# Byte-valued window offsets for the accumulator, and a new order for the softmax weights and the carry factor in each chunk across VectorE, ScalarE and TensorE

A Trainium2 kernel in raw Bass, reviewed for correctness before it was run.

## The reference

~~~python
import numpy as np
import jax
import jax.numpy as jnp
def _softmax(x, axis=-1):
    return jax.nn.softmax(x, axis=axis)
def _gelu(x):
    return jax.nn.gelu(x, approximate=True)
def _silu(x):
    return jax.nn.silu(x)
def _sigmoid(x):
    return jax.nn.sigmoid(x)
def _layernorm(x, axis=-1, eps=1e-05):
    m = jnp.mean(x, axis=axis, keepdims=True)
    v = jnp.var(x, axis=axis, keepdims=True)
    return (x - m) / jnp.sqrt(v + eps)
def _scatter_add(tgt, idx, src, axis=0):
    return tgt.at[idx].add(src)
def _segment_sum(src, seg, n):
    return jax.ops.segment_sum(src, seg, n)
kernel_name = 'mk_gnn_preln_d1_gnn_r8_646952'
def setup_inputs(seed: int=0):
    np.random.seed(seed)
    _w = jnp.asarray
    def _rec_inputs():
        import jax
        import jax.numpy as jnp
        _gk = jax.random.key(seed)
        x = -0.000202 + 1 * jax.random.normal(jax.random.fold_in(_gk, 1), (12500, 64), jnp.float32)
        src = jax.random.randint(jax.random.fold_in(_gk, 2), (200000,), 0, 12500, jnp.int32)
        dst = jax.random.randint(jax.random.fold_in(_gk, 3), (200000,), 0, 12500, jnp.int32)
        _o = jnp.argsort(dst, stable=True)
        src = src[_o]
        dst = dst[_o]
        edge_attr_64 = -8.16379e-05 + 0.999858 * jax.random.normal(jax.random.fold_in(_gk, 12), (200000, 64), jnp.float32)
        return (x, src, dst, edge_attr_64)
    x, src, dst, edge_attr_64 = _rec_inputs()
    def _L0_gnn_setup():
        import jax, jax.numpy as jnp
        import numpy as np
        N_NODES = 12500
        N_EDGES = 200000
        IN_SIZE = 64
        OUT_SIZE = 64
        N_HEADS = 2
        NEG_SLOPE = 0.2
        BN_EPS = 1e-05
        key = jax.random.key(seed)
        ks = jax.random.split(key, 8)
        atom = jax.random.normal(ks[0], (N_NODES, IN_SIZE), dtype=jnp.float32)
        bond = jax.random.normal(ks[1], (N_EDGES, IN_SIZE), dtype=jnp.float32)
        W = jax.random.normal(ks[2], (IN_SIZE, OUT_SIZE * N_HEADS), dtype=jnp.float32) * 0.1
        attn_l = jax.random.normal(ks[3], (N_HEADS, OUT_SIZE), dtype=jnp.float32) * 0.1
        attn_r = jax.random.normal(ks[4], (N_HEADS, OUT_SIZE), dtype=jnp.float32) * 0.1
        bn_gamma = jnp.ones((OUT_SIZE,), dtype=jnp.float32)
        bn_beta = jnp.zeros((OUT_SIZE,), dtype=jnp.float32)
        src = jax.random.randint(ks[5], (N_EDGES,), 0, N_NODES, dtype=jnp.int32)
        dst = jax.random.randint(ks[6], (N_EDGES,), 0, N_NODES, dtype=jnp.int32)
        return {'atom': atom, 'bond': bond, 'W': W, 'attn_l': attn_l, 'attn_r': attn_r, 'bn_gamma': bn_gamma, 'bn_beta': bn_beta, 'src': src, 'dst': dst}
    _L0_gnn_all = _L0_gnn_setup()
    _L0_gnn_in = {k: v for k, v in _L0_gnn_all.items() if k in ('W', 'attn_l', 'attn_r', 'bn_gamma', 'bn_beta')}
    del _L0_gnn_all
    return {'x': x, 'src': src, 'dst': dst, 'edge_attr_64': edge_attr_64, 'L0_gnn_W': _L0_gnn_in['W'], 'L0_gnn_attn_l': _L0_gnn_in['attn_l'], 'L0_gnn_attn_r': _L0_gnn_in['attn_r'], 'L0_gnn_bn_gamma': _L0_gnn_in['bn_gamma'], 'L0_gnn_bn_beta': _L0_gnn_in['bn_beta']}
def reference(x, src, dst, edge_attr_64, L0_gnn_W, L0_gnn_attn_l, L0_gnn_attn_r, L0_gnn_bn_gamma, L0_gnn_bn_beta):
    import jax
    import jax.numpy as jnp
    def _L0_gnn_ref(atom, bond, W, attn_l, attn_r, bn_gamma, bn_beta, src, dst):
        import jax, jax.numpy as jnp
        import numpy as np
        N_NODES = 12500
        N_EDGES = 200000
        IN_SIZE = 64
        OUT_SIZE = 64
        N_HEADS = 2
        NEG_SLOPE = 0.2
        BN_EPS = 1e-05
        N = atom.shape[0]
        H, D = attn_l.shape
        h_edge = ((atom[src] + bond) @ W).reshape(-1, H, D)
        h_node = (atom @ W).reshape(-1, H, D)
        el = jnp.einsum('ehd,hd->eh', h_edge, attn_l)
        er = jnp.einsum('nhd,hd->nh', h_node, attn_r)
        s = el + er[dst]
        s = jnp.where(s > 0, s, NEG_SLOPE * s)
        smax = jax.ops.segment_max(s, dst, num_segments=N)
        ex = jnp.exp(s - smax[dst])
        denom = jax.ops.segment_sum(ex, dst, num_segments=N)
        alpha = ex / denom[dst]
        ft = jax.ops.segment_sum(h_edge * alpha[..., None], dst, num_segments=N)
        h = ft.mean(axis=1)
        mu = h.mean(axis=0)
        var = h.var(axis=0)
        h = (h - mu) / jnp.sqrt(var + BN_EPS) * bn_gamma + bn_beta
        h = jax.nn.relu(h)
        return h
    h = jnp.maximum(_layernorm(x, axis=-1), 0.0)
    x = x + _L0_gnn_ref(h, edge_attr_64, L0_gnn_W, L0_gnn_attn_l, L0_gnn_attn_r, L0_gnn_bn_gamma, L0_gnn_bn_beta, src, dst)
    return x
_drawn_inputs = setup_inputs
def setup_inputs(seed=0):
    import zlib
    import numpy as np
    out = dict(_drawn_inputs(seed))
    spreads = {'L0_gnn_bn_gamma': (1.0, 0.2), 'L0_gnn_bn_beta': (0.0, 0.1)}
    factors = {}
    for name, (base, spread) in spreads.items():
        noise = np.random.default_rng([zlib.crc32(name.encode()), seed]).standard_normal(out[name].shape)
        drawn = base * np.exp(spread * noise) if base else spread * noise
        out[name] = jnp.asarray(drawn.astype(out[name].dtype))
    for name, factor in factors.items():
        out[name] = (out[name] * factor).astype(out[name].dtype)
    return out
~~~

## The kernel before

This version passed the check below.

Parts that the change does not touch are left out, as marked.

~~~python
import concourse.bass as bass
from concourse import mybir
from contextlib import ExitStack
N, E, F, H = 12500, 200000, 64, 2
P = 128
EPP = 2
GROUP = P * EPP
WIN = 32
CG = 16
CT = CG * EPP
NQ = 4
GQ, TQ = CG // NQ, CT // NQ
RAW = 2
LEAD = 5
CHUNK = CG * GROUP
OC = P // CG
NCH = -(-E // CHUNK)
NGR = -(-E // GROUP)
NGP = NCH * CG
RP = 112
RG = NGP // RP
assert RP * RG == NGP
FULL = E // GROUP
TAIL = E - FULL * GROUP
assert FULL + 1 == NGR
FH = F + H
NB4 = 4
NOG = -(-NCH // OC)
OWC = H * OC * NB4
EPAD = NGP * GROUP
NACC = N + WIN
NP_, NB = 125, 100
assert NP_ * NB == N
PS = (0, 112, 125)
EW_ROWS = 12512
F1 = F + 1
BIG = 1.0e37
NEG_SLOPE, LN_EPS, BN_EPS = 0.2, 1e-5, 1e-5
BP = 96
GT = 125
SROW = H + H * (F + 1)
assert E % GT == 0 and N % GT == 0
NR = 2
ZBL = NP_ * NR
NZ = N // ZBL
assert NZ * ZBL == N
LAG = 2
BN6 = 6
PRE = NZ - 6
NH = N // EPP
ROW_BUFS = 4
ROW_FIRST = NCH - 1
BATCH = 16
BATCHES = (3, 2)
ROW_SPAN, ROW_SHARE = 8, 5
COL_G = 12
COL_FIRST = NCH
COL_BUFS = 4
COL_BATCH = 32
COL_BATCHES = (6, 1)
COL_ROUND = sum(COL_BATCHES)
# ... lines 62 to 77 left out
ROW_CHUNKS = [c for c in range(NCH) if row_tiles(c)]
# ... lines 79 to 82 left out
ZIN = NZ - 1
def z_upto(c):
    return max(0, min(c - LAG + 1 + 2 * (c == NCH - 1), ZIN))
def gnn_kernel(nc, x, src, dst, ea, w_l, gb_l, src_l, src_q, src_c, dst_l, dst_pad, dst_n, dst_r, base_l, base_q, base_o, ea_t, out):
    f32, i32, u8 = mybir.dt.float32, mybir.dt.int32, mybir.dt.uint8
    ALU, ACT, AX = mybir.AluOpType, mybir.ActivationFunctionType, mybir.AxisListType
    def view(ap, dims, off=0):
        return bass.AP(ap.tensor, ap.offset + off, [list(ap.ap[0])] + [list(d) for d in dims])
    with ExitStack() as ctx:
        def sb(name, shape, dt=f32):
            return ctx.enter_context(nc.sbuf_tensor(name, shape, dt))
        def sem(name):
            return ctx.enter_context(nc.semaphore(name))
        h_tab = nc.dram_tensor("h_tab", (N, FH), f32, kind="Internal").ap()
        er_tab = nc.dram_tensor("er_tab", ((EW_ROWS + WIN) * H,), f32, kind="Internal").ap()
        hT_tab = nc.dram_tensor("hT_tab", (F, N), f32, kind="Internal").ap()
        state_tab = nc.dram_tensor("state_tab", (N, SROW), f32, kind="Internal").ap()
        acc = sb("acc", [P, H, NACC])
        accf = acc[:, :, :].rearrange("p h n -> p (h n)")
        GS, ES, BS = CT * FH, CT * F1, CG // 2 * GROUP
        XR = GS + ES + BS
        work = sb("work", [P, XR + NZ * NR * F])
        assert XR <= NZ * NR * F and (NCH - 1) % 2 == 0 and EPP * NH == N
        gat = [view(work[:, :], [[CG * FH, EPP], [FH, CG], [1, FH]], i * XR) for i in range(2)]
        edge = [view(work[:, :], [[CG * F1, EPP], [F1, CG], [1, F1]], i * XR + GS) for i in range(2)]
        bt = [view(work[:, :], [[GROUP, CG // 2], [1, GROUP]], i * XR + GS + ES) for i in range(2)]
        xres = view(work[:, :], [[NR * F, NZ], [1, NR * F]], XR)
        zT = view(accf, [[NP_, NZ], [1, NP_]])
        Z_IN = NZ - 5
        HALF = F // H
        CP = P - HALF
        hT_cols = view(acc[CP:P, 0, :], [[NACC, H], [1, N]])
        onehot = sb("onehot", [P, CT, WIN])
        scaled = sb("scaled", [P, CT, H, WIN])
        ohT_i = sb("ohT_i", [P, NB4, GROUP], i32)
        ohT = ohT_i[:, :, :].bitcast(f32)
        srcI = sb("srcI", [P, NCH, EPP, CG], i32)
        rel_i = sb("rel_i", [P, NCH, EPP, CG], i32)
        rel = rel_i[:, :, :, :].bitcast(f32)
        er_run = sb("er_run", [P, NOG, WIN, H])
        er_idx = sb("er_idx", [P, NOG], i32)
        er_all = sb("er_all", [P, NOG * OWC])
# ... lines 125 to 160 left out
        TAILC, HEADC, CONNF, LINKF, CONNB, LINKB = range(6)
# ... lines 162 to 180 left out
        BOTH, MU, AVG, DEV, VAR, STD, SCALE, SHIFT = (slice(a, b) for a, b in ((0, 2), (2, 3), (3, 4), (4, 5), (5, 6), (6, 7),
# ... lines 182 to 184 left out
        GW = GROUP + 1
# ... lines 186 to 214 left out
        CLEAR = [(taken[0], H * NACC), (0, NB * F), (NB * F, 2 * NB * F), (2 * NB * F, taken[0])]
# ... lines 216 to 233 left out
        pt = [ctx.enter_context(nc.psum_tensor(f"pt{i}", [P, 512], f32)) for i in range(2)]
        p_s = ctx.enter_context(nc.psum_tensor("p_s", [P, 512], f32))
        p_m = ctx.enter_context(nc.psum_tensor("p_m", [P, 512], f32))
        p_r = ctx.enter_context(nc.psum_tensor("p_r", [P, 512], f32))
        p_q = ctx.enter_context(nc.psum_tensor("p_q", [P, 512], f32))
        po = [ctx.enter_context(nc.psum_tensor(f"po{i}", [P, 512], f32)) for i in range(2)]
# ... lines 240 to 252 left out
        QS = [(0, 24), (24, 48), (48, 72), (72, 100)]
        TURN = [(0, 2)] + [(b, b + 4) for b in range(2, NZ, 4)]
        assert TURN[-1][1] == NZ
        AFF = [(0, 2), (2, 6), (6, 10), (10, 18), (18, 26), (26, 38), (38, NZ)]
        OUT = [(0, 2), (2, 6), (6, 14), (14, 22), (22, 30), (30, 38), (38, 46), (46, NZ)]
# ... lines 258 to 356 left out
        q_sum = sem("q_sum")
        q_new = sem("q_new")
        q_stored = sem("q_stored")
        q_free = sem("q_free")
        q_state_in = sem("q_state_in")
        q_state_turned = sem("q_state_turned")
        q_state_ok = sem("q_state_ok")
        q_done = sem("q_done")
        r_steps = sem("r_steps")
        r_made = sem("r_made")
        r_ok = sem("r_ok")
        r_turned = sem("r_turned")
        r_kept = sem("r_kept")
        def base_regs(c, g0, g1, which=mybir.EngineType.DVE):
            return list(nc.values_load_multi_w_load_instructions(
                bases[0:1, c * CG + g0:c * CG + g1], engines=[which], min_val=0, max_val=N,
                skip_runtime_bounds_check_because="bases was clamped to [0, N] when it was made")[1])
        def groups_in(c):
            return min(CG, NGR - c * CG)
        def sums_of(c):
            if c < NCH - 1:
                return [(0, 8), (8, CG)]
            return [(g, min(g + 4, groups_in(c))) for g in range(0, groups_in(c), 4)]
        def sum_home(c, g):
            if c < NCH - 1:
                return po[g // 8], (g % 8) * H * WIN
            return (po[0], po[1], pt[1], p_s)[g // 4], (g % 4) * H * WIN
        SUMS = 2 * (NCH - 1) + len(sums_of(NCH - 1))
        def tiles_of(c, k):
            return [(j, g) for g in range(k * GQ, (k + 1) * GQ) for j in range(EPP)
                    if (c * CG + g) * GROUP + j * P < E
                    and (j, g) not in row_tiles(c) + col_tiles(c)]
        def far_regs(c, o0, o1):
            return nc.values_load_multi_w_load_instructions(
                offs[c:c + 1, o0:o1], engines=[mybir.EngineType.SP], min_val=0, max_val=(N - 1) * FH * 4,
                skip_runtime_bounds_check_because="src and dst hold numbers of nodes")[1]
        col_batches = [(c, j, r0) for c in range(NCH) for j, g in col_tiles(c) for r0 in range(0, P, COL_BATCH)]
        assert len(col_batches) <= COL_ROUND * (NCH - COL_FIRST)
        def col_regs(c, o0, o1, which):
            return nc.values_load_multi_w_load_instructions(
                coffs[c:c + 1, o0:o1], engines=[which], min_val=0, max_val=N - 1,
                skip_runtime_bounds_check_because="src and dst hold numbers of nodes")[1]
        h_bytes = h_tab.rearrange("n f -> (n f)").bitcast(u8)
        def gathers_upto(c, k):
            return sum(len(tiles_of(i, k)) for i in range(c % 2, c + 1, 2))
        def if_flag(eng, which):
            eng.wait_ge(flag_ok, 1)
            r = nc.values_load(flag, engines=[which], min_val=0, max_val=1)
# ... lines 405 to 412 left out
        HT = [(i, min(i + 4, NB // EPP)) for i in range(0, NB // EPP, 4)]
        HT_OF = [[n for n, (i, _) in enumerate(HT) if b0 <= i * EPP < b1] for b0, b1 in QS]
# ... lines 415 to 421 left out
        ENG = mybir.EngineType
# ... lines 423 to 425 left out
        def _(sp):
            sp.dma_start(srcI[:, 0:RAW], src_l[:, 0:RAW]).then_inc(src0_in, 16)
            sp.dma_start(srcI[:, RAW:NCH], src_l[:, RAW:NCH]).then_inc(src_in, 16)
            sp.dma_start(drw_i[0:RP], bass.AP(dst_pad.tensor, 1, [[GROUP, RP], [RP * GROUP, RG], [1, GW]])).then_inc(drw_in, 16)
            def load_bond(c):
                if c >= 2:
# ... lines 432 to 441 left out
            load_bond(0)
            sp.dma_start(bases[:, :], base_l.rearrange("(p e) -> p e", p=1)).then_inc(bases_in, 16)
            sp.dma_start(base_b, bass.AP(base_l.tensor, 0, [[0, P], [1, NGP]])).then_inc(base_in, 16)
            for a in range(CG // NB4):
                sp.dma_start(base_4[a * WIN:(a + 1) * WIN].rearrange("p c b -> p (c b)"),
                             bass.AP(base_q.tensor, a * NCH * NB4, [[0, WIN], [1, NCH * NB4]])).then_inc(base_in, 16)
            sp.dma_start(rel_i[:, :], dst_l[:, :]).then_inc(dst_in, 16)
            load_dst(0)
# ... lines 450 to 459 left out
            for p0, p1 in zip(PS, PS[1:]):
                sp.dma_start(er_tab[0:N * H].rearrange("(p b) -> p b", b=NB * H)[p0:p1],
                             er[p0:p1].rearrange("p b h -> p (b h)")).then_inc(ertab_in, 16)
            sp.dma_start(er_tab[N * H:(EW_ROWS + WIN) * H].rearrange("(p e) -> p e", p=1), zrow[:, :]).then_inc(ertab_in, 16)
            sp.wait_ge(hrow_ok, len(QS))
            for p0, p1 in zip(PS, PS[1:]):
# ... lines 466 to 486 left out
            for c in range(1, NCH):
# ... lines 488 to 493 left out
                if c >= ROW_FIRST - 1:
                    sp.wait_ge(p_turned, c)
                    load_rows(c, 1)
            sp.wait_ge(zT_ok, Z_IN)
            sp.dma_start(zT[F:P, 0:Z_IN, :], view(acc[0:F, 1, :], [[NP_, Z_IN], [1, NP_]])).then_inc(z_packed, 16)
            sp.wait_ge(sums_made, 2 * (NCH - 1))
            sp.wait_ge(elh_ok, NQ * NCH)
# ... lines 501 to 503 left out
            with if_flag(sp, ENG.SP):
# ... lines 505 to 507 left out
                with sp.Fori(0, E // GT) as i:
                    sp.wait_ge(q_free, i + 1)
                    for t, sm, a in ((g_src, q_src, src), (g_dst, q_dst, dst)):
                        sp.dma_start(t, a[bass.ds(i * GT, GT)].rearrange("(p o) -> p o", o=1)).then_inc(sm, 16)
                    row = dst[bass.ds(i * GT, GT)]
                    sp.dma_start(g_row_i, row.rearrange("(o e) -> o e", o=1).broadcast_to([GT, GT])).then_inc(q_row, 16)
                    sp.dma_start(g_ea, ea[bass.ds(i * GT, GT), :]).then_inc(q_ea, 16)
                sp.wait_ge(q_free, E // GT + 1)
                with sp.Fori(0, N // GT) as b:
                    sp.wait_ge(q_state_turned, b + 1)
                    sp.dma_start(g_old, state_tab[bass.ds(b * GT, GT), :]).then_inc(q_state_in, 16)
            for i, (b0, b1) in enumerate(OUT):
                sp.wait_ge(y_ok, 1 + [t1 for _, t1 in TURN].index(b1))
# ... lines 521 to 524 left out
        def _(pool):
            nc.gpsimd.iota(part_i[:, :], [[1, 1]], base=0, channel_multiplier=1).then_inc(const_ok, 1)
            nc.gpsimd.memset(ident[:, :], 0.0).then_inc(const_ok, 1)
            nc.gpsimd.iota(iota_i[:, :], [[1, WIN]], base=0, channel_multiplier=0).then_inc(const_ok, 1)
            pool.wait_ge(const_ok, 3)
            nc.gpsimd.affine_select(out=ident[:, :], in_=ident[:, :], compare_op=ALU.not_equal, fill=1.0, base=0,
# ... lines 531 to 536 left out
            def keep_step(c, at):
                if c >= LEAD:
                    keep_step_late(c, at)
                elif c == RAW + 2:
                    if at == 7:
                        pool.wait_ge(sums_made, 2 * (c - 2))
                    elif at == 16:
                        pool.wait_ge(p_turned, c - 1)
                    elif at == 27:
                        pool.wait_ge(p_turned, c)
                elif c == RAW + 1:
                    if at == 4:
                        pool.wait_ge(scores_made, c - 2)
                    elif at == 11:
                        pool.wait_ge(p_turned, c - 2)
                    elif at == 19:
                        pool.wait_ge(sums_made, 2 * (c - 2))
                    elif at == 27:
                        pool.wait_ge(p_turned, c - 1)
                elif c == RAW:
                    if at == 15:
# ... lines 558 to 564 left out
            def keep_step_late(c, at):
# ... lines 566 to 568 left out
                elif at == (13 if last else 17):
                    pool.wait_ge(p_turned, c - (c == LEAD or last))
                elif last and at == 22:
                    pool.wait_ge(sums_made, 2 * c)
# ... lines 573 to 625 left out
        def _(act):
# ... lines 627 to 678 left out
            for a, b in CLEAR[0:3]:
                nc.scalar.activation(accf[0:F1, a:b], view(zero1[0:F1, :], [[0, b - a]]), ACT.Copy).then_inc(acc_zeroed, 1)
            raw_squares(1)
            raw_roots(1)
# ... lines 683 to 685 left out
            for a, b in CLEAR[3:]:
                nc.scalar.activation(accf[0:F1, a:b], view(zero1[0:F1, :], [[0, b - a]]), ACT.Copy).then_inc(acc_zeroed, 1)
            def z_keep(b, turned, kept):
                act.wait_ge(turned, b + 1)
                nc.scalar.activation(zT[:, b, :], z_turned(b), ACT.Copy).then_inc(kept, 1)
            def z_keep_halves(b):
                act.wait_ge(zT_made, b + 1)
                for r in range(NR):
                    kept = nc.scalar.activation(acc[0:F, r, b * NP_:(b + 1) * NP_], z_turned(b)[r * F:(r + 1) * F], ACT.Copy)
                kept.then_inc(zT_ok, 1)
            def load_cols(c):
                b0 = COL_ROUND * (c - COL_FIRST + 2)
                for cc, j, r0 in col_batches[b0:b0 + COL_BATCHES[0]]:
                    n = cols_upto(cc - 1) + j
                    if n >= COL_BUFS:
                        act.wait_ge(cols_read, n - COL_BUFS + 1)
                    for i, r in enumerate(col_regs(cc, j * P + r0, j * P + r0 + COL_BATCH, ENG.Activation), r0):
                        copied = nc.scalar.activation(view(cols[0:HALF, n % COL_BUFS, 0, i:i + 1], [[P, H]]),
                                                      view(acc[CP:P, 0, bass.ds(r, 1)], [[NACC, H]]), ACT.Copy)
                    copied.then_inc(cols_ok, 1)
            def chunk(c):
                if c == NCH - 1:
                    z_keep(NZ - 5, zT_made, zT_ok)
                if c == NCH - 1:
                    z_keep(NZ - 4, zT_made, zT_ok)
                act.wait_ge(open_diff, c + 1)
                if c:
                    act.wait_ge(open_all, c)
                nc.scalar.activation(fexp[:, :], fdif[:, :], ACT.Exp).then_inc(open_exp, 1)
                act.wait_ge(diff_ok, c + 1)
                if c:
                    act.wait_ge(p_turned, c)
                nc.scalar.activation(pT[:, :], sdif[:, :], ACT.Exp).then_inc(p_ok, 1)
                if c < NCH - 1:
                    for b in z_seen(c):
                        z_keep_halves(b)
                if COL_FIRST - 2 <= c < NCH - 2:
                    load_cols(c)
            def root_table():
                act.wait_ge(open_all, NCH)
                nc.scalar.activation(fexp[:, 0:1], ones[0:1, 0:1], ACT.Sqrt).then_inc(root_warm, 1)
            def closing():
                chunk(NCH - 1)
                for b in range(NZ - 3, NZ):
                    if b == NZ - 1:
                        root_table()
                        act.wait_ge(last_read, 1)
                    z_keep(b, zT_made, zT_ok)
# ... lines 734 to 737 left out
            with if_flag(act, ENG.Activation):
                closing()
                with act.Fori(0, E // GT) as i:
                    act.wait_ge(q_diff, i + 1)
                    nc.scalar.activation(g_ex, g_dif, ACT.Exp).then_inc(q_exp, 1)
                act.wait_ge(z_packed, 16)
                for b in range(NZ):
# ... lines 745 to 759 left out
        def _(pe):
            mm = nc.tensor.matmul
            def z_block(b, made, kept):
                before = [a for a in range(b) if z_bank(a) is z_bank(b)]
                if before:
                    pe.wait_ge(kept, before[-1] + 1)
                for r in range(NR):
                    for hd in range(H):
                        c0 = (r * H + hd) * F1
                        m = mm(z_bank(b)[0:NP_, c0:c0 + F1], view(acc[0:F1, hd, 0:1], [[NR, NP_]], b * ZBL + r),
                               wz[:, hd, :], start=True, stop=True)
                m.then_inc(made, 1)
            def z_turn(b, read, turned):
                pe.wait_ge(read, b + 1)
                nc.tensor.transpose(z_turned(b), zn[0:NP_, b % 2].rearrange("p r f -> p (r f)"), ident[0:NP_, 0:NP_]
                                    ).then_inc(turned, 1)
            def er_table():
                for n, (i0, i1) in enumerate(HT):
                    pe.wait_ge(h_ok, 1 + [n in ns for ns in HT_OF].index(True))
                    if n >= 2:
                        pe.wait_ge(hT_ok, n - 1)
# ... lines 781 to 862 left out
            pe.wait_ge(odd_ok, 1)
            mm(odd_ps, ones[0:RP, :], odd_n[0:RP, 0:1], start=True, stop=True).then_inc(odd_sum, 1)
            turn(1, 0)
            turn(1, 1)
# ... lines 867 to 870 left out
            def chunk(c):
                new_z = range(z_upto(c - 1), z_upto(c)) if c >= LAG else range(0)
                if c == NCH - 1:
                    pe.wait_ge(sums_added, 2 * c)
                    z_block(NZ - 4, z_made, zT_ok)
                    z_turn(NZ - 5, z_ok, zT_made)
                far_scores(c)
                for b in z_seen(c) if c < NCH - 1 else [NZ - 4]:
                    z_turn(b, z_ok, zT_made)
                if c == NCH - 1:
                    pe.wait_ge(e_ok, NQ * c + NQ - 1)
                    z_block(NZ - 3, z_made, zT_ok)
                    z_block(NZ - 2, z_made, zT_ok)
                if RAW <= c + 1 < NCH:
                    turn(c + 1, 0)
                    turn(c + 1, 1)
                    bond_scores(c + 1)
                pe.wait_ge(open_exp, c + 1)
                mm(fb_ps, ones[0:1, 0:F1], fexp[:, :], start=True, stop=True).then_inc(open_all, 1)
                pe.wait_ge(p_ok, c + 1)
                for j in range(EPP):
                    m = nc.tensor.transpose(p_e[:, :, j, :], pT[:, j * P:(j + 1) * P], ident[0:R2, 0:R2])
                m.then_inc(p_turned, 1)
                if RAW <= c + 1 < NCH:
                    turn(c + 1, 2)
                if c == NCH - 2:
                    for b in new_z:
                        pe.wait_ge(sums_added, 2 * c)
                        z_block(b, z_made, zT_ok)
                if c == NCH - 1:
                    z_turn(NZ - 3, z_ok, zT_made)
                    pe.wait_ge(zT_ok, NZ - 3)
                pe.wait_ge(e_ok, NQ * (c + 1))
                for i, (g0, g1) in enumerate(sums_of(c)):
                    if g0 == 0 or c == NCH - 1:
                        pe.wait_ge(scaled_ok, c + 1 + i)
                    if c and g0 % 8 == 0:
                        pe.wait_ge(sums_added, 2 * (c - 1) + g0 // 8 + 1)
                    for g in range(g0, g1):
                        bank, w0 = sum_home(c, g)
                        for j in range(EPP):
                            m = mm(bank[0:F1, w0:w0 + H * WIN], edge[c % 2][:, j, g, :],
                                   scaled[:, j * CG + g, :, :].rearrange("p h w -> p (h w)"),
                                   start=(j == 0), stop=(j == EPP - 1))
# ... lines 915 to 935 left out
            with if_flag(pe, ENG.PE):
                closing()
                with pe.Fori(0, E // GT) as i:
                    pe.wait_ge(q_diag, i + 1)
                    mm(p_s[0:GT, 0:H * GT], ones[0:GT, 0:GT], g_diag.rearrange("p h e -> p (h e)"),
                       start=True, stop=True).then_inc(q_scores, 1)
                    pe.wait_ge(q_terms, i + 1)
                    mm(p_m[0:GT, 0:H * F1], g_same, g_u.rearrange("p h f -> p (h f)"),
                       start=True, stop=True).then_inc(q_sum, 1)
                pe.sem_inc(q_state_turned, 1)
                with pe.Fori(0, N // GT) as b:
# ... lines 947 to 959 left out
            mm(p_s[:, 0:2], fold[:, 0, :], col[:, BOTH], start=True, stop=True)
            mm(p_s[:, 2:3], fold[:, 1, :], col[:, 0:1], start=True, stop=True).then_inc(bn_sum, 1)
            for n, (b0, b1) in enumerate(TURN):
                pe.wait_ge(z_normed, 1 + [b0 < a1 for _, a1 in AFF].index(True))
                if n >= len(out_banks):
                    pe.wait_ge(y_ok, n - len(out_banks) + 1)
# ... lines 966 to 970 left out
        def _(dve):
# ... lines 972 to 977 left out
            def also(ins):
                done[1] += 1
                ins.then_inc(done[0], 1)
            def signal(s):
                dve.sem_inc(s, 1)
            step(v.memset(ones[:, :], 1.0))
# ... lines 984 to 1135 left out
            def penalties(c):
# ... lines 1137 to 1146 left out
                dve.wait_ge(drow_free, c + 1)
                step(v.tensor_scalar(pen[:, :], pen[:, :], -BIG, None, ALU.mult))
                step(v.tensor_copy(view(ends[:, CONNF, :], [[(CONNB - CONNF) * R2, 2], [1, 1]]), view(pen[:, :], [[GROUP, 2], [1, 1]])))
            def make_onehot(c):
                step(v.tensor_tensor(onehot[:, :, :], view(iota, [[0, CT], [1, WIN]]),
                                     view(rel[:, c], [[1, CT], [0, WIN]]), ALU.is_equal))
            def make_near(c):
                dve.wait_ge(near_in, 16 * (c + 1))
# ... lines 1155 to 1157 left out
                                view(own[:, :, :], [[CG, NB4], [0, H], [1, CG]]), ALU.mult).then_inc(near_ok, 1)
            dve.wait_ge(offs_in, 16)
            step(v.tensor_scalar(offs[0:NCH, :], offs[0:NCH, :], float(FH * 4), None, ALU.mult))
            signal(offs_ok)
            dve.wait_ge(odd_sum, 1)
            step(v.tensor_scalar(flag_n[:, 0:1], odd_ps[BP:BP + 1], 0.0, None, ALU.is_gt))
            dve.wait_ge(bases_in, 16)
            dve.wait_ge(const_ok, 5)
            step(v.tensor_copy(due[:, 0, :], view(bases, [[CG, NCH - LAG]], LAG * CG)))
            step(v.tensor_copy(due[:, 1, :], due_i))
            step(v.tensor_tensor(due[:, 2, :], due[:, 0, :], due[:, 1, :], ALU.is_lt))
            step(v.tensor_reduce(flag_n[:, 1:2], due[:, 2, :], AX.X, ALU.max))
            step(v.tensor_tensor(flag, flag_n[:, 0:1], flag_n[:, 1:2], ALU.max))
            step(v.tensor_scalar(flag_n[:, 0:1], flag, float(N), None, ALU.mult))
            step(v.tensor_scalar(bases, bases, flag_n[:, 0:1], float(N), ALU.max, ALU.min))
            signal(flag_ok)
            signal(lent_free)
            penalties(0)
            centred(1)
            normalised(1)
            dve.wait_ge(own_turned, 1)
            whole = NCH // OC
            step(v.tensor_copy(er_all[:, 0:whole * OWC], po[0][:, 0:whole * OWC]))
            step(v.tensor_copy(view(er_all[:, :], [[OC * NB4, H], [1, NCH % OC * NB4]], whole * OWC),
                               view(po[0][:, :], [[OC * NB4, H], [1, NCH % OC * NB4]], whole * OWC)))
            make_near(0)
            scored(1)
            for k in range(NQ):
                make_e(1, k)
            dve.wait_ge(ident_ok, 1)
            step(v.tensor_tensor(fold[:, 0, :].rearrange("p (r f) -> p r f", r=NR), view(ident[:, :], [[0, NR], [1, F]]),
                                 view(ident[:, :], [[0, NR], [1, F]], F), ALU.add))
            step(v.tensor_scalar(fold[:, 0, :], fold[:, 0, :], 1.0 / NR, None, ALU.mult))
            step(v.tensor_tensor(fold[:, 1, :], ident[:, :], fold[:, 0, :], ALU.subtract))
            node, t, u = (a[0:NCH, :] for a in (coffs, coffs_t, coffs_u))
            dve.wait_ge(coffs_in, 16)
            step(v.tensor_scalar(t, node, 1311.0, None, ALU.mult))
            step(v.tensor_scalar(t, t, 17, None, ALU.logical_shift_right))
            step(v.scalar_tensor_tensor(node, t, -float(NB), node, ALU.mult, ALU.add))
            step(v.tensor_scalar(u, node, 0.0, None, ALU.is_lt))
            step(v.tensor_tensor(t, t, u, ALU.subtract))
            step(v.scalar_tensor_tensor(node, u, float(NB), node, ALU.mult, ALU.add))
            step(v.tensor_scalar(u, node, 1, None, ALU.bitwise_and))
            step(v.tensor_scalar(node, node, 1, None, ALU.logical_shift_right))
            step(v.scalar_tensor_tensor(t, node, float(NP_), t, ALU.mult, ALU.add))
            step(v.scalar_tensor_tensor(node, u, float(NH), t, ALU.mult, ALU.add))
            signal(coffs_ok)
            def z_block(b, made, read, turned):
                z = z_bank(b)[0:NP_, :]
                n, zb = zw[0:NP_], zn[0:NP_, b % 2]
                dve.wait_ge(made, b + 1)
                step(v.tensor_scalar(rden[0:NP_], view(z, [[H * F1, NR], [F1, H]], F), 1e-30, float(H), ALU.max, ALU.mult))
                step(v.reciprocal(rden[0:NP_], rden[0:NP_]))
                step(v.tensor_tensor(n, view(z, [[H * F1, NR], [F1, H], [1, F]]),
                                     view(rden[0:NP_, 0, :], [[H, NR], [1, H], [0, F]]), ALU.mult))
                if b >= 2:
                    dve.wait_ge(turned, b - 1)
                v.tensor_tensor(zb, n[:, :, 0, :], n[:, :, 1, :], ALU.add).then_inc(read, 1)
            def z_stat(b, kept):
# ... lines 1217 to 1242 left out
            def chunk(c):
# ... lines 1244 to 1249 left out
                else:
# ... lines 1251 to 1254 left out
                    make_onehot(c)
                    base = base_regs(c, 0, 4)
                dve.wait_ge(scores_made, c + 1)
                step(v.tensor_scalar(s_low[:, :], sT_ps, NEG_SLOPE, None, ALU.mult))
                v.tensor_tensor(sL, sT_ps, s_low[:, :], ALU.max).then_inc(scores_ok, 1)
                dve.wait_ge(scores_ok, c + 1)
                also(v.tensor_tensor_scan(fw, pen[:, 0:GROUP], sL, -BIG, ALU.add, ALU.max))
                step(v.tensor_tensor_scan(view(bw, [[-1, GROUP]], GROUP - 1), view(pen[:, :], [[-1, GROUP]], GROUP),
                                          view(sL, [[-1, GROUP]], GROUP - 1), -BIG, ALU.add, ALU.max))
                step(v.tensor_copy(view(ends[:, TAILC, :], [[(HEADC - TAILC) * R2, 2], [1, 1]]),
                                   view(scans[:, :], [[1, 2], [1, 1]], GROUP - 1)))
                step(v.transpose(rows[:, :, :].rearrange("p i r -> p (i r)"), ends[:, :, :].rearrange("p i r -> p (i r)")))
                def rw(i, hd):
                    return rows[0:1, i, hd * CG:(hd + 1) * CG]
                for hd in range(H):
                    also(v.tensor_tensor_scan(tail_in[:, hd, 1:CG + 1], rw(LINKF, hd), rw(TAILC, hd),
                                              tail_in[:, hd, 0:1], ALU.add, ALU.max))
                    (step if hd else also)(v.tensor_tensor_scan(view(head_in[:, hd, :], [[-1, CG]], CG - 1),
                                              view(rw(LINKB, hd), [[-1, CG]], CG - 1),
                                              view(rw(HEADC, hd), [[-1, CG]], CG - 1), -BIG, ALU.add, ALU.max))
                also(v.tensor_tensor(cin, tail_in[:, :, 0:CG],
                                     rows[0:1, CONNF, :].rearrange("p (h g) -> p h g", h=H), ALU.add))
                step(v.tensor_tensor(cout, head_in[:, :, 1:CG + 1],
                                     rows[0:1, CONNB, :].rearrange("p (h g) -> p h g", h=H), ALU.add))
                step(v.tensor_tensor(fmax[:, :, :], cin[:, :, 0:1], head_in[:, :, 0:1], ALU.max))
                step(v.tensor_tensor(fdif[:, :], cin[:, :, 0], fmax[:, :, 0], ALU.subtract))
                signal(open_diff)
                also(v.transpose(cc[:, :, :].rearrange("p i r -> p (i r)"), carry[:, :, :].rearrange("p i r -> p (i r)")))
                step(v.tensor_tensor(mx_ps, fw, bw, ALU.max))
                step(v.scalar_tensor_tensor(mx_ps, pen_first[:, :], cc[:, 0, 0:1], mx_ps, ALU.add, ALU.max))
                step(v.scalar_tensor_tensor(mx[:, :], pen_last[:, :], cc[:, 1, 0:1], mx_ps, ALU.add, ALU.max))
                v.tensor_tensor(sdif[:, :], sL, mx[:, :], ALU.subtract).then_inc(diff_ok, 1)
                if last:
                    z_block(NZ - 3, z_made, z_ok, zT_made)
                else:
                    also(v.tensor_copy(tail_in[:, :, 0:1], tail_in[:, :, CG:CG + 1]))
                    base += base_regs(c, 4, 8)
                if RAW <= c + 1 < NCH:
                    make_e(c + 1, 0)
                if last:
                    z_stat(NZ - 5, zT_ok)
                dve.wait_ge(p_turned, c + 1)
                if c:
                    dve.wait_ge(sums_made, 2 * c)
                if last:
                    for g0, g1 in sums_of(c):
                        for j in range(EPP):
                            t0, n = j * CG + g0, g1 - g0
                            part_ok = v.tensor_tensor(scaled[:, t0:t0 + n, :, :], view(onehot[:, t0:t0 + n, :], [[WIN, n], [0, H], [1, WIN]]),
                                                      view(p_m[:, t0:t0 + 1], [[1, n], [CT, H], [0, WIN]]), ALU.mult)
                        part_ok.then_inc(scaled_ok, 1)
                    z_stat(NZ - 4, zT_ok)
                    z_stat(NZ - 3, zT_ok)
                else:
                    v.tensor_tensor(scaled[:, :, :, :], view(onehot[:, :, :], [[WIN, CT], [0, H], [1, WIN]]),
                                    view(p_m[:, 0:H * CT], [[1, CT], [CT, H], [0, WIN]]), ALU.mult).then_inc(scaled_ok, 1)
                    base += base_regs(c, 8, CG)
                if c + 1 < NCH:
                    make_near(c + 1)
                if c == NCH - 2:
                    dve.wait_ge(scaled_ok, c + 1)
                    make_onehot(c + 1)
                    z_block(NZ - 5, z_made, z_ok, zT_made)
                for b in z_seen(c) if not last else []:
                    z_stat_halves(b)
                if RAW <= c + 1 < NCH - 1:
                    make_e(c + 1, 1)
                if c + 1 < NCH:
                    penalties(c + 1)
                if c == 0:
                    dve.wait_ge(acc_zeroed, len(CLEAR))
                dve.wait_ge(open_all, c + 1)
                at = acc[0:F1, :, bass.ds(base[0], 1)]
                if c:
                    dve.wait_ge(sums_added, 2 * c)
                also(v.tensor_tensor(at, at, fb_ps.unsqueeze(2), ALU.mult))
                for i, (g0, g1) in enumerate(sums_of(c)):
                    dve.wait_ge(sums_made, 2 * c + i + 1)
                    for g in range(g0, g1):
                        at = acc[0:F1, :, bass.ds(base[g], WIN)]
                        bank, w0 = sum_home(c, g)
                        added = v.tensor_tensor(at, at, bank[0:F1, w0:w0 + H * WIN].rearrange("p (h w) -> p h w", h=H),
                                                ALU.add)
                        if i and g == g0:
                            added.wait_op(sums_added, 2 * c + i, "sem-ge")
                        else:
                            added.wait_op(done[0], done[1], "sem-ge")
                        if g + 1 < g1:
                            also(added)
                        else:
                            added.then_inc(sums_added, 1)
                    if i < COL_BATCHES[1] and COL_FIRST - 2 <= c < NCH - 2:
                        load_cols(c, i)
                    if g1 == 8 and RAW <= c + 1 < NCH:
                        make_e(c + 1, 2 if c + 1 < NCH - 1 else 1)
            def closing():
# ... lines 1351 to 1446 left out
            for n, (b0, b1) in enumerate(TURN):
                dve.wait_ge(z_back, n + 1)
                v.scalar_tensor_tensor(xres[0:NP_, b0:b1], view(out_banks[n % len(out_banks)][0:NP_, :],
                                                                [[NR * F, b1 - b0], [1, NR * F]]), 0.0,
                                       xres[0:NP_, b0:b1], ALU.max, ALU.add).then_inc(y_ok, 1)
_INS = ["x", "src", "dst", "edge_attr_64"]
def kernel(**inputs):
# ... lines 1454 to 1488 left out
    for name, given in [(n, inputs[n]) for n in _INS] + list(lay.items()):
        a = _np.ascontiguousarray(given)
        arrays[f"in_{name}"] = a
        args.append(nc.dram_tensor(f"in_{name}", a.shape, _mybir.dt.from_np(a.dtype), kind="ExternalInput").ap())
    args.append(nc.dram_tensor("out_0", (N, F), _mybir.dt.float32, kind="ExternalOutput").ap())
# ... lines 1494 to 1497 left out
~~~

## The change

The window bases are multiplied by four once in the prologue, so that VectorE's register-addressed slices of `acc` need no scaling per instruction. The slices go through a byte view and are cast back to f32. Within each chunk, the edge weights `pT` and their transposes now come before the small carry factor `fexp` and its broadcast matmul. This shortens the path from the scores to `scaled`, and VectorE picks up the carry factor's completion just before it builds `scaled`.

~~~diff
--- before.py
+++ after.py
@@ -97,8 +97,9 @@
         er_tab = nc.dram_tensor("er_tab", ((EW_ROWS + WIN) * H,), f32, kind="Internal").ap()
         hT_tab = nc.dram_tensor("hT_tab", (F, N), f32, kind="Internal").ap()
         state_tab = nc.dram_tensor("state_tab", (N, SROW), f32, kind="Internal").ap()
         acc = sb("acc", [P, H, NACC])
+        acc_bytes = acc[:, :, :].bitcast(u8)
         accf = acc[:, :, :].rearrange("p h n -> p (h n)")
         GS, ES, BS = CT * FH, CT * F1, CG // 2 * GROUP
         XR = GS + ES + BS
         work = sb("work", [P, XR + NZ * NR * F])
@@ -368,10 +369,10 @@
         r_turned = sem("r_turned")
         r_kept = sem("r_kept")
         def base_regs(c, g0, g1, which=mybir.EngineType.DVE):
             return list(nc.values_load_multi_w_load_instructions(
-                bases[0:1, c * CG + g0:c * CG + g1], engines=[which], min_val=0, max_val=N,
-                skip_runtime_bounds_check_because="bases was clamped to [0, N] when it was made")[1])
+                bases[0:1, c * CG + g0:c * CG + g1], engines=[which], min_val=0, max_val=N * 4,
+                skip_runtime_bounds_check_because="bases was clamped to [0, N] and then turned to bytes when it was made")[1])
         def groups_in(c):
             return min(CG, NGR - c * CG)
         def sums_of(c):
             if c < NCH - 1:
@@ -707,16 +708,16 @@
                 if c == NCH - 1:
                     z_keep(NZ - 5, zT_made, zT_ok)
                 if c == NCH - 1:
                     z_keep(NZ - 4, zT_made, zT_ok)
+                act.wait_ge(diff_ok, c + 1)
+                if c:
+                    act.wait_ge(p_turned, c)
+                nc.scalar.activation(pT[:, :], sdif[:, :], ACT.Exp).then_inc(p_ok, 1)
                 act.wait_ge(open_diff, c + 1)
                 if c:
                     act.wait_ge(open_all, c)
                 nc.scalar.activation(fexp[:, :], fdif[:, :], ACT.Exp).then_inc(open_exp, 1)
-                act.wait_ge(diff_ok, c + 1)
-                if c:
-                    act.wait_ge(p_turned, c)
-                nc.scalar.activation(pT[:, :], sdif[:, :], ACT.Exp).then_inc(p_ok, 1)
                 if c < NCH - 1:
                     for b in z_seen(c):
                         z_keep_halves(b)
                 if COL_FIRST - 2 <= c < NCH - 2:
@@ -884,14 +885,14 @@
                 if RAW <= c + 1 < NCH:
                     turn(c + 1, 0)
                     turn(c + 1, 1)
                     bond_scores(c + 1)
-                pe.wait_ge(open_exp, c + 1)
-                mm(fb_ps, ones[0:1, 0:F1], fexp[:, :], start=True, stop=True).then_inc(open_all, 1)
                 pe.wait_ge(p_ok, c + 1)
                 for j in range(EPP):
                     m = nc.tensor.transpose(p_e[:, :, j, :], pT[:, j * P:(j + 1) * P], ident[0:R2, 0:R2])
                 m.then_inc(p_turned, 1)
+                pe.wait_ge(open_exp, c + 1)
+                mm(fb_ps, ones[0:1, 0:F1], fexp[:, :], start=True, stop=True).then_inc(open_all, 1)
                 if RAW <= c + 1 < NCH:
                     turn(c + 1, 2)
                 if c == NCH - 2:
                     for b in new_z:
@@ -1169,8 +1170,9 @@
             step(v.tensor_reduce(flag_n[:, 1:2], due[:, 2, :], AX.X, ALU.max))
             step(v.tensor_tensor(flag, flag_n[:, 0:1], flag_n[:, 1:2], ALU.max))
             step(v.tensor_scalar(flag_n[:, 0:1], flag, float(N), None, ALU.mult))
             step(v.tensor_scalar(bases, bases, flag_n[:, 0:1], float(N), ALU.max, ALU.min))
+            step(v.tensor_scalar(bases, bases, 4.0, None, ALU.mult))
             signal(flag_ok)
             signal(lent_free)
             penalties(0)
             centred(1)
@@ -1275,16 +1277,15 @@
                 also(v.tensor_tensor(cin, tail_in[:, :, 0:CG],
                                      rows[0:1, CONNF, :].rearrange("p (h g) -> p h g", h=H), ALU.add))
                 step(v.tensor_tensor(cout, head_in[:, :, 1:CG + 1],
                                      rows[0:1, CONNB, :].rearrange("p (h g) -> p h g", h=H), ALU.add))
-                step(v.tensor_tensor(fmax[:, :, :], cin[:, :, 0:1], head_in[:, :, 0:1], ALU.max))
-                step(v.tensor_tensor(fdif[:, :], cin[:, :, 0], fmax[:, :, 0], ALU.subtract))
-                signal(open_diff)
                 also(v.transpose(cc[:, :, :].rearrange("p i r -> p (i r)"), carry[:, :, :].rearrange("p i r -> p (i r)")))
                 step(v.tensor_tensor(mx_ps, fw, bw, ALU.max))
                 step(v.scalar_tensor_tensor(mx_ps, pen_first[:, :], cc[:, 0, 0:1], mx_ps, ALU.add, ALU.max))
                 step(v.scalar_tensor_tensor(mx[:, :], pen_last[:, :], cc[:, 1, 0:1], mx_ps, ALU.add, ALU.max))
                 v.tensor_tensor(sdif[:, :], sL, mx[:, :], ALU.subtract).then_inc(diff_ok, 1)
+                step(v.tensor_tensor(fmax[:, :, :], cin[:, :, 0:1], head_in[:, :, 0:1], ALU.max))
+                v.tensor_tensor(fdif[:, :], cin[:, :, 0], fmax[:, :, 0], ALU.subtract).then_inc(open_diff, 1)
                 if last:
                     z_block(NZ - 3, z_made, z_ok, zT_made)
                 else:
                     also(v.tensor_copy(tail_in[:, :, 0:1], tail_in[:, :, CG:CG + 1]))
@@ -1293,8 +1294,9 @@
                     make_e(c + 1, 0)
                 if last:
                     z_stat(NZ - 5, zT_ok)
                 dve.wait_ge(p_turned, c + 1)
+                dve.wait_ge(open_all, c + 1)
                 if c:
                     dve.wait_ge(sums_made, 2 * c)
                 if last:
                     for g0, g1 in sums_of(c):
@@ -1322,17 +1324,16 @@
                 if c + 1 < NCH:
                     penalties(c + 1)
                 if c == 0:
                     dve.wait_ge(acc_zeroed, len(CLEAR))
-                dve.wait_ge(open_all, c + 1)
-                at = acc[0:F1, :, bass.ds(base[0], 1)]
+                at = acc_bytes[0:F1, :, bass.ds(base[0], 4)].bitcast(f32)
                 if c:
                     dve.wait_ge(sums_added, 2 * c)
                 also(v.tensor_tensor(at, at, fb_ps.unsqueeze(2), ALU.mult))
                 for i, (g0, g1) in enumerate(sums_of(c)):
                     dve.wait_ge(sums_made, 2 * c + i + 1)
                     for g in range(g0, g1):
-                        at = acc[0:F1, :, bass.ds(base[g], WIN)]
+                        at = acc_bytes[0:F1, :, bass.ds(base[g], WIN * 4)].bitcast(f32)
                         bank, w0 = sum_home(c, g)
                         added = v.tensor_tensor(at, at, bank[0:F1, w0:w0 + H * WIN].rearrange("p (h w) -> p h w", h=H),
                                                 ALU.add)
                         if i and g == g0:
~~~

## The check

The check is the build for the chip, then a run in the instruction-level simulator with its race detector on. The run must end, and the outputs must be finite and agree with the reference within bounds. The ways it can end:

A. it passes
B. a data race: two accesses to the same memory (SBUF, PSUM or DRAM) that nothing orders, a PSUM bank conflict among them
C. a semaphore race: a wait that different increments can meet, or an increment or clear that is not ordered with a wait and can change what the wait sees
D. deadlock or hang: instructions wait on each other for ever, whether the build finds the cycle, the simulator stops, or the run times out
E. NaN or inf turns up in an output or on the way
F. wrong values: finite, but they differ from the reference by more than the check allows
G. a read of memory that was never written or still holds another tile's data, or an access out of bounds
H. the build refuses the kernel: no space, an operand or instruction that the hardware rules do not allow, or a check of the builder such as low-precision accumulation
I. the chip stops the program with an error

## The review, before the run

**Carry factor on VectorE.** `fmax` and `fdif` now follow `sdif`.
- Their inputs `cin` and `head_in` are complete, because the `cout` line is a `step`.
- Nothing between there and `fdif` writes either input. The `tail_in[:, :, 0:1]` copy comes after and touches neither operand of `fdif`.
- `fdif` no longer counts in `done`. It carries `.then_inc(open_diff, 1)`, so the increment fires when the result has landed.
- The next chunk rewrites `cin`, `fmax` and `fdif`. These writes follow `dve.wait_ge(open_all, c + 1)`. That wait closes the chain `fdif`, `open_diff`, ScalarE `open_exp`, TensorE `open_all`.

**ScalarE buffers.**
- `pT` is rewritten after `p_turned >= c`, and `fexp` after `open_all >= c`. Each wait moved together with its activation.
- `root_table` writes `fexp` only after `open_all >= NCH`, that is 49.

**PSUM `p_e`/`p_m`.** The transposes of chunk c overwrite what VectorE read for `scaled` in chunk c-1. TensorE already waited for `scaled_ok` in that chunk's sums, so they are ordered.

**PSUM `fb_ps`.** This is the place where the swap could bite.
- The matmul used to precede the transposes, so `p_turned` implied that it was done. It now follows them, and `p_turned` no longer covers it.
- If it shares a bank with `p_m`, VectorE's read for `scaled` could collide with it. The added `dve.wait_ge(open_all, c + 1)` before `scaled` closes that.
- The old window for the matmul against VectorE ran from `signal(open_diff)` to the late `open_all` wait, less what `p_turned` covered. The new window starts later and ends at the moved wait, so it adds no VectorE access.
- Against ScalarE, `z_keep_halves` had no wait on this chunk's `open_all` before the change either. No new unordered pair appears.
- Overwriting `fb_ps` after its last read is safe. The multiply is an `also`, and a later `step` waits for it before `fdif` can raise `open_diff`.
- A `start=True` matmul after the transposes clears bits but not data (the Trainium skill, "PSUM — Partial Sum Buffer"). `p_e` therefore keeps its values.

**Deadlock.**
- - VectorE waits for neither exponential between `sdif` and `fdif`.
- ScalarE then runs `pT` and `fexp` in that order, and TensorE consumes them in that order.
- `turn(c + 1, 2)` still follows both. `make_e(c + 1, 0)` still precedes VectorE's waits.
- In the last chunk, the `z_block` and `z_turn` calls that VectorE needs first are issued before the `p_ok` wait.
- Chunk 0 has no back-waits.

**Counts.** `open_diff`, `open_exp`, `open_all`, `diff_ok`, `p_ok` and `p_turned` each rise once per chunk, from one producer each, and are awaited at `c + 1`.

**Byte offsets.**
- `due` copies `bases` before the multiply. `base_b` and `base_4` are separate loads.
- The multiply is a `step` before `signal(flag_ok)` and before any `base_regs` call on VectorE.
- The largest value is 12500 * 4 = 50000. That is exact in fp32 arithmetic and multiplied only once.
- The widest slice ends at 50000 + 128 = 50128, which is NACC * 4 = 12532 * 4, so it is within bounds. The flagged route, where every base is N, reaches the same end.
- Both uses of `base[...]` shown were converted, with sizes 4 and WIN * 4. They cast back to [F1, H, 1] and [F1, H, WIN].
- The byte view's head step of 50128 would not fit a signed 16-bit step. The operand handed to the instruction is f32 again, with step 12532 as before.
- Each start is a multiple of four, which satisfies the fp32 alignment rule in "SBUF — State Buffer".

**Least trust.** `acc_bytes[0:F1, :, bass.ds(base[g], WIN * 4)].bitcast(f32)` deserves the least. It casts a pattern whose offset is a register, and the builder must rescale that offset without demanding a static proof of divisibility. `h_bytes` with byte-valued `far_regs` is a close precedent, but its use is not shown. An unshown consumer of `bases` in elements would also give wrong values. The existing code offers no sign of one.

**Numerics.** The arithmetic on the data is unchanged.

A 86%, B 4%, C 1%, D 2%, E 0.5%, F 2.5%, G 1%, H 2.5%, I 0.5%.

Forecast: A

## The result

The version passed the check.

## An earlier try

An earlier version of this change failed with a data race:

~~~text
PsumBankConflict: PSUM bank conflict (core 0): DVE READ(p_m) and the earlier PE WRITE(p_m) both use PSUM bank 3, partitions 0-31, and nothing orders them: the earlier instruction is PE instruction #208 and engine DVE is only synchronized with PE instructions through #207. Two engines may not access one 2048-byte PSUM bank within the same 32-partition quadrant at the same time, reads included and whether or not their bytes overlap (here partitions 0-64 on PE and 0-127 on DVE): the bank is one single-ported RAM per partition and the hardware does not arbitrate. On trn2 the NEFF runs to completion and NRT reports TRAINIUM_NC_ERROR_TYPE_PSUM_COLLISION (NRT_EXEC_COMPLETED_WITH_ERR, code 1004), a colliding read can return corrupted data and a colliding Activation or DVE write is mostly dropped; measured for every pairing of a PE write, an Activation read or write and a DVE read or write in one block, clean across quadrants and across banks. Order the two with a semaphore wait, or put them on different banks. (neuron-cc's scheduler fences such pairs, in a pass concourse does not run; Tile serializes the accesses to each PSUM bank.)
[cut]
~~~

From that version to this one:

~~~diff
--- before.py
+++ after.py
@@ -1289,18 +1289,19 @@
                     z_block(NZ - 3, z_made, z_ok, zT_made)
                 else:
                     also(v.tensor_copy(tail_in[:, :, 0:1], tail_in[:, :, CG:CG + 1]))
                     base += base_regs(c, 4, 8)
                 if RAW <= c + 1 < NCH:
                     make_e(c + 1, 0)
                 if last:
                     z_stat(NZ - 5, zT_ok)
                 dve.wait_ge(p_turned, c + 1)
+                dve.wait_ge(open_all, c + 1)
                 if c:
                     dve.wait_ge(sums_made, 2 * c)
                 if last:
                     for g0, g1 in sums_of(c):
                         for j in range(EPP):
                             t0, n = j * CG + g0, g1 - g0
                             part_ok = v.tensor_tensor(scaled[:, t0:t0 + n, :, :], view(onehot[:, t0:t0 + n, :], [[WIN, n], [0, H], [1, WIN]]),
                                                       view(p_m[:, t0:t0 + 1], [[1, n], [CT, H], [0, WIN]]), ALU.mult)
                         part_ok.then_inc(scaled_ok, 1)
@@ -1318,19 +1319,18 @@
                     z_block(NZ - 5, z_made, z_ok, zT_made)
                 for b in z_seen(c) if not last else []:
                     z_stat_halves(b)
                 if RAW <= c + 1 < NCH - 1:
                     make_e(c + 1, 1)
                 if c + 1 < NCH:
                     penalties(c + 1)
                 if c == 0:
                     dve.wait_ge(acc_zeroed, len(CLEAR))
-                dve.wait_ge(open_all, c + 1)
                 at = acc_bytes[0:F1, :, bass.ds(base[0], 4)].bitcast(f32)
                 if c:
                     dve.wait_ge(sums_added, 2 * c)
                 also(v.tensor_tensor(at, at, fb_ps.unsqueeze(2), ALU.mult))
                 for i, (g0, g1) in enumerate(sums_of(c)):
                     dve.wait_ge(sums_made, 2 * c + i + 1)
                     for g in range(g0, g1):
                         at = acc_bytes[0:F1, :, bass.ds(base[g], WIN * 4)].bitcast(f32)
                         bank, w0 = sum_home(c, g)
~~~

## Which parts matter

Each of these was run through the same check:

- the change without its part at lines 711 to 718 (from `act.wait_ge(open_diff, c + 1)`) of the kernel before: passed the check
- the change without its part at lines 888 to 894 (from `pe.wait_ge(open_exp, c + 1)`) of the kernel before: passed the check
- the change without its part at lines 1287 to 1297 (from `if last:`) of the kernel before: read memory that it had not written, or went out of bounds ("RuntimeError: Attempt to read data for psum tensor p_m (id: 4) accessed memory that's uninitialized")

## Why

**The bank that `fb_ps` shares with `p_e`.** In TensorE's chunk the transposes now come first. `m.then_inc(p_turned, 1)` is followed by `pe.wait_ge(open_exp, c + 1)` and the matmul into `fb_ps`. `p_turned` therefore says nothing about that matmul.

VectorE's read of `p_m` for `scaled` stands behind `dve.wait_ge(p_turned, c + 1)`. The change adds `dve.wait_ge(open_all, c + 1)` right there. `open_all` is raised by the matmul itself, so the read starts only after TensorE's write to the bank is over.

The earlier try decides this. It differed only in having that wait further down, before the `fb_ps` multiply, and the detector reported a conflict on `p_m`. The TensorE write covered partitions 0-64, which is F1 = 65 rows, the shape of the `fb_ps` matmul. VectorE was synchronized only through the instruction before it, which fits the transpose that raises `p_turned`. Disjoint bytes did not help, since the rule is per bank and quadrant. Moving the one wait up turned the failure into a pass.

**The same wait also covers the multiply.** `also(v.tensor_tensor(at, at, fb_ps.unsqueeze(2), ALU.mult))` comes later in VectorE's order, so the earlier wait still protects it.

In the run without lines 1287 to 1297, counting from the hunk header puts two insertions in that range: the moved `fmax`/`fdif` and the early wait. The two deletions lie outside it. Read that way, `open_diff` is never raised and VectorE has no wait on `open_all`. The multiply then reads a `fb_ps` that no matmul has written. The message, uninitialized `p_m`, agrees with this reading but does not name the instruction.

**The next chunk's transposes.** Of the two TensorE writes into that bank discussed here, they now come first in the trip. Their guard runs from the previous multiply, through VectorE's `done` chain and `sdif`, to `diff_ok`, `p_ok` and `pe.wait_ge(p_ok, c + 1)`.

**The two swaps.** The change passed without the ScalarE swap, and it passed without the TensorE swap. Between `sdif` and `fdif` VectorE waits for neither exponential, so either order on ScalarE or TensorE can finish. Neither swap is needed for correctness. The transposes-first order is what makes the early wait necessary.

**`fdif` and its signal.** `.then_inc(open_diff, 1)` sits on the producing instruction, so ScalarE's `fexp` reads finished data. In ScalarE's `chunk`, `fexp` is rewritten only after `act.wait_ge(open_all, c)`, and its wait moved with it.

**Byte offsets.** The multiply by 4.0 comes after the clamp to N and before `signal(flag_ok)`. The largest base is 12500 * 4 = 50000, and the window ends at 50000 + 128 = 50128 = 12532 * 4, the row's end. Both slices use byte sizes, 4 and `WIN * 4`. Multiplying before the clamp would have capped byte offsets at 12500 and sent later windows to wrong columns (not run).

**Not settled.** No run isolates the byte offsets. Nothing shown says whether the change is faster.

## On a chip

Nothing shown was run on a chip, so the gain in time from the new order is open. The code keeps the register-held starts of the two changed slices a multiple of four. This matters because the Trainium skill's "SBUF — State Buffer" says that such a start is not checked for alignment and that a misaligned one has not been tried.

## The review in hindsight

The review was right. The deciding step was "`p_turned` no longer covers it", followed by the added `dve.wait_ge(open_all, c + 1)` "before `scaled` closes that". The earlier try shows that exactly this wait separates the race from the pass.

It left the bank as an "if"; the two tool messages agree with `fb_ps` lying in `p_m`.

One gap is real. For the previous chunk's `fb_ps` read it argued only about the next matmul, through `fdif` and `open_diff`. For the transposes it cited `scaled_ok`, which VectorE raises before it reads `fb_ps`. After the swap the transposes write the bank first, so their guard against that read is `pe.wait_ge(p_ok, c + 1)`, fed by `diff_ok`. The conclusion stands, but this link was not stated.

The worry about a register-offset slice cast back to f32 proved unfounded for the build and the run.

## What to carry to other kernels

When two producers on one engine swap places, list every consumer that must come after both and whose wait on the later one had also covered the earlier one, and, unless something else orders it after the earlier one, give it a wait of its own. For PSUM, make that list by bank and quadrant: a read of other bytes in the same bank still needs the wait. Before moving a wait earlier on the same engine, check that the producer does not depend, directly or through another engine, on anything the waiting engine does in between, and that nothing can write the bank again before the later reader has read it.
